# A change to a kernel

A Trainium2 kernel in raw Bass. Each change is traced through the code before it is run; then its result is given, and at the end why.

## The inputs

From the reference program:

~~~python
kernel_name = 'mk_adaln_ffn_d1_seqx_r4_4c2e21'
~~~

The reference program's inputs, by name, type and shape:

~~~text
x: float32 [8, 512, 256]
itok_B_0_6: int32 [8]
L0_cond_down_w: float32 [8, 256, 128]
L0_cond_down_b: float32 [8, 128]
L0_cond_up_w: float32 [8, 128, 256]
L0_cond_up_b: float32 [8, 256]
L0_cond_ln_g: float32 [8, 256]
L0_cond_ln_b: float32 [8, 256]
L0_ffn_w_gate: float32 [768, 256]
L0_ffn_w_up: float32 [768, 256]
L0_ffn_w_down: float32 [256, 768]
~~~

## The kernel

This version passes the check below.

~~~python
from contextlib import ExitStack
import concourse.bass as bass
from concourse import mybir
P = 128
F32 = mybir.dt.float32
I16 = mybir.dt.int16
I32 = mybir.dt.int32
ALU = mybir.AluOpType
ACT = mybir.ActivationFunctionType
AX = mybir.AxisListType
BLOCK = 32
W_QMAX = 7.0
A_QMAX = 32767.0
TINY = 1e-12
LN_EPS = 1e-5
SIG_STEPS = 65536.0
INT_ROUND = 1.5 * 2.0 ** 23
def adaln_ffn_kernel(nc, x, profile, down_w, down_b, up_w, up_b, ln_g, ln_b, w_gate, w_up, w_down, out):
    T, S, H = x.shape
    NPROF, _, K = down_w.shape
    I = w_gate.shape[0]
    Q = S // P
    HC, IC = H // P, I // P
    NPAIR = IC // 2
    TE = HC * S
    TI = IC * S
    HALF = TI // 2
    WN = HC * I
    KEEP = T // 2
    UPS_BESIDE_GATE, UMAX_BESIDE_GATE, SPREAD_H_AT, HABS_BESIDE_UP = 14, 4, 16, 7
    TOP_AT = 4
    ACT_BLOCKS = 3
    WARM = (7, 7, 8, 7, 14)
    assert S == 512 and K == P and IC % 2 == 0 and T % 4 == 0 and Q % 2 == 0
    x_t = x.rearrange("t (p q) h -> t p (q h)", q=Q)
    out_t = out.rearrange("t (p q) h -> t p (q h)", q=Q)
    spill = nc.dram_tensor("up_spill", [KEEP, P, TI], F32, kind="Internal").ap()
    with ExitStack() as ctx:
        def sb(name, shape, dt=F32):
            return ctx.enter_context(nc.sbuf_tensor(name, shape, dt))
        def sem(name):
            return ctx.enter_context(nc.semaphore(name))
        gbuf = sb("gbuf", [P, (T + 1) * TI])
        wgT = gbuf[:, 0:WN]
        CQ = T * TE
        UQ0 = CQ - HALF
        ubuf = sb("ubuf", [P, CQ + KEEP * TI])
        wuT = sb("wuT", [P, WN])
        wdT = sb("wdT", [P, WN])
        gint = sb("gint", [P, 2, HALF], I16)
        NPC = 1 + 2 * HC
        ids = sb("ids", [NPROF, T], I32)
        hot = sb("hot", [NPROF, T])
        prof_i = sb("prof_i", [NPROF, 1], I32)
        prof = sb("prof", [NPROF, 1])
        sc = sb("sc", [P, 32])
        mx = sb("mx", [P, 3 * T])
        mx2 = sb("mx2", [P, 2 * T + 1])
        top = sb("top", [P, T + 1])
        topi = sb("topi", [P, 1], I16)
        pm = sb("pm", [P, 2])
        row = sb("row", [1, 2])
        ones = sb("ones", [1, P])
        ident = sb("ident", [P, P])
        ps = ctx.enter_context(nc.psum_tensor("ps", [P, 8, 512], F32))
        h16 = gbuf[:, 0:T * TI].bitcast(I16)
        uq16 = ubuf[:, UQ0:UQ0 + T * HALF].bitcast(I16)
        def hq(t, half):
            return h16[:, bass.ds(2 * TI * t + HALF * half, HALF)]
        def habs(t):
            return h16[:, 2 * TI * t + TI:2 * TI * (t + 1)]
        def freed(t):
            return gbuf[:, TI * t + HALF:TI * (t + 1)]
        def gtile(t, half=None):
            o = TI * t + TI
            return gbuf[:, bass.ds(o, TI)] if half is None else gbuf[:, bass.ds(o + HALF * half, HALF)]
        def uslot(s):
            return ubuf[:, bass.ds(CQ + TI * s, TI)]
        at = [WN]
        def cut(buf, n):
            at[0] += n
            return buf[:, at[0] - n:at[0]]
        xs = [cut(gbuf, TE) for _ in range(T)]
        wd = [cut(gbuf, HC * K) for _ in range(T)]
        wu = [cut(gbuf, H) for _ in range(T)]
        bu = [cut(gbuf, H) for _ in range(T)]
        xT = [cut(gbuf, TE) for _ in range(2)]
        xb = [cut(gbuf, TE) for _ in range(2)]
        ys = [cut(gbuf, TE) for _ in range(2)]
        yn = [cut(gbuf, TE) for _ in range(2)]
        zT = [cut(gbuf, S) for _ in range(2)]
        prows = cut(gbuf, K + 2 * H)[0:NPROF, :]
        NB = WN // BLOCK
        wscale = cut(gbuf, 3 * 2 * NB).rearrange("p (m k n) -> p m k n", m=3, k=2)
        stats = cut(gbuf, 2 * Q * 6).rearrange("p (s q n) -> p s q n", s=2, q=Q)
        assert at[0] <= (T + 1) * TI
        at[0] = CQ
        wnat = [cut(ubuf, WN) for _ in range(3)]
        wdeq = [cut(ubuf, WN) for _ in range(3)]
        pcols = cut(ubuf, NPC * T).rearrange("p (n t) -> p n t", t=T)
        mv = cut(ubuf, 2 * Q * 2).rearrange("p (s q n) -> p s q n", s=2, q=Q)
        rstd, nmean, nmr = (cut(ubuf, 2 * Q).rearrange("p (s q) -> p s q", s=2) for _ in range(3))
        half_neg = cut(ubuf, Q)
        assert at[0] <= CQ + KEEP * TI
        assert HALF == WN
        turn16 = [wuT[:, :].bitcast(I16), gint[:, :, :].rearrange("p a n -> p (a n)")]
        oq32 = [ubuf[:, TI * s:TI * (s + 1)] for s in range(2)]
        xr = [freed(T - 4 + s)[:, 0:TE] for s in range(2)]
        ot = [freed(T - 2 + s)[:, 0:TE] for s in range(2)]
        assert 2 * TI <= UQ0 and TE <= HALF
        back = [[ubuf[:, 0:TI]], [ubuf[:, TI:2 * TI]], [freed(0), freed(1)], [freed(2), freed(3)]]
        assert T - KEEP == len(back)
        def pieces_of(t):
            if t >= KEEP:
                return back[t - KEEP]
            return [uslot(0)[:, HALF * h:HALF * (h + 1)] for h in range(2)] if t == 0 else [uslot(t)]
        ends = [sum(len(pieces_of(i)) for i in range(t + 1)) for t in range(T)]
        ids_in, prow_in = sem("ids_in"), sem("prow_in")
        x_in = [sem(f"x_in{t}") for t in range(T)]
        w_in = [sem(f"w_in{t}") for t in range(T)]
        wnat_in = [sem(f"wnat_in{m}") for m in range(3)]
        const_ok, hot_ok = sem("const_ok"), sem("hot_ok")
        pcol_ps, pcol_sb = sem("pcol_ps"), sem("pcol_sb")
        pow_ok, yn2_ok = sem("pow_ok"), sem("yn2_ok")
        xT_ps, xT_sb, z_ps, z_sb, y_ps, y_sb = (sem(n) for n in ("xT_ps", "xT_sb", "z_ps", "z_sb", "y_ps", "y_sb"))
        xb_ok, stat_ok, mv_ok, var_ok, rstd_ok, yn_ok = (sem(n) for n in ("xb_ok", "stat_ok", "mv_ok", "var_ok", "rstd_ok", "yn_ok"))
        c_ps, c_sb, cmax_ok = sem("c_ps"), sem("c_sb"), sem("cmax_ok")
        wamax_ok, wscale_ok, wwhole_ok, wint_ok, wdeq_ok, wT_ps, wT_sb = (
            sem(n) for n in ("wamax_ok", "wscale_ok", "wwhole_ok", "wint_ok", "wdeq_ok", "wT_ps", "wT_sb"))
        max_ok, maxT_ps, max_row, max_bc = (sem(n) for n in ("max_ok", "maxT_ps", "max_row", "max_bc"))
        calc = sem("calc")
        cround, cq_ok = sem("cround"), sem("cq_ok")
        pair_ps = sem("pair_ps")
        pair_sb = sem("pair_sb")
        gmax_ok, umax_ok = sem("gmax_ok"), sem("umax_ok")
        gtop_ok, top_ok, topi_ok, topsig_ok, neg_ok = (sem(n) for n in ("gtop_ok", "top_ok", "topi_ok", "topsig_ok", "neg_ok"))
        kg_ok, kh_ok, ku_ok = sem("kg_ok"), sem("kh_ok"), sem("ku_ok")
        gint_ok, sig_ok, sigq_ok, h_ok = (sem(n) for n in ("gint_ok", "sig_ok", "sigq_ok", "h_ok"))
        spilled = sem("spilled")
        reload = [sem(f"reload{i}") for i in range(T - KEEP)]
        hq_ok, habs_ok, uq_ok, uabs_ok, omax_ok = (sem(n) for n in ("hq_ok", "habs_ok", "uq_ok", "uabs_ok", "omax_ok"))
        oq16_ok, oq32_ok, o_ps, o_sb = (sem(n) for n in ("oq16_ok", "oq32_ok", "o_ps", "o_sb"))
        xr_in = [sem(f"xr_in{s}") for s in range(2)]
        stored = [sem(f"stored{s}") for s in range(2)]
        turns = [[(1, wuT, 0, 8, 6)], [(1, wuT, 8, 12, 6), (2, wdT, 0, 4, 7)], [(2, wdT, 4, 12, 6)]]
        NTURN = len(turns)
        assert IC * HC == 12
        S_C, INV_C, S_G, K_G, S_U, K_U, S_H, K_H, S_HU, S_O, K_O, S_GS, NS_G, TMP = range(14)
        def col(k):
            return sc[:, k:k + 1]
        ctx.enter_context(nc.allow_non_contiguous_dma(reason="rows of biases"))
        block = ctx.enter_context(nc.Block())
        @block.sync
        def _(sp):
            sp.dma_start(xs[0], x_t[0]).then_inc(x_in[0], 16)
            sp.dma_start(ids[:, :], profile.rearrange("(a t) -> a t", a=1).to_broadcast([NPROF, T])).then_inc(ids_in, 16)
            sp.dma_start(prows[:, 0:K], down_b).then_inc(prow_in, 16)
            sp.dma_start(prows[:, K:K + H], ln_g).then_inc(prow_in, 16)
            sp.dma_start(prows[:, K + H:K + 2 * H], ln_b).then_inc(prow_in, 16)
            sp.wait_ge(ids_in, 16)
            for t in range(T):
                r = sp.value_load(ids[0:1, t:t + 1], min_val=0, max_val=NPROF - 1)
                sp.dma_start(wd[t].rearrange("p (c k) -> p c k", c=HC),
                             down_w[bass.ds(r, 1), :, :].rearrange("a (c p) k -> p (a c) k", p=P)).then_inc(w_in[t], 16)
                sp.dma_start(wu[t], up_w[bass.ds(r, 1), :, :].rearrange("a k h -> k (a h)")).then_inc(w_in[t], 16)
                sp.dma_start(bu[t], up_b[bass.ds(r, 1), :].to_broadcast([P, H])).then_inc(w_in[t], 16)
                if t + 1 < T:
                    sp.dma_start(xs[t + 1], x_t[t + 1]).then_inc(x_in[t + 1], 16)
                for m, (after, w) in enumerate(((0, w_gate), (T - 2, w_up), (T - 1, w_down))):
                    if t == after:
                        sp.dma_start(wnat[m].rearrange("p (c k) -> p c k", k=w.shape[1]),
                                     w.rearrange("(c p) k -> p c k", p=P)).then_inc(wnat_in[m], 16)
            for n in range(KEEP):
                sp.wait_ge(pair_sb, 3 + NPAIR * (T + 1 + n))
                sp.dma_start(spill[n], uslot(n)).then_inc(spilled, 16)
                sp.wait_ge(spilled, 16 * n + 16)
            sp.wait_ge(pair_ps, 2 * T * NPAIR)
            for i, places in enumerate(back):
                if len(places) > 1:
                    sp.wait_ge(omax_ok, ends[2 * (i - 1) - 1])
                for k, place in enumerate(places):
                    n = TI // len(places)
                    sp.dma_start(place, spill[i][:, n * k:n * (k + 1)]).then_inc(reload[i], 16)
            sp.wait_ge(omax_ok, ends[T - 3])
            for s in range(2):
                sp.dma_start(xr[s], x_t[s]).then_inc(xr_in[s], 16)
            with sp.Fori(0, T // 2 - 1) as k:
                for s in range(2):
                    sp.wait_ge(o_sb, 2 * k + s + 1)
                    sp.wait_ge(omax_ok, ends[T - 1])
                    sp.dma_start(out_t[bass.ds(2 * k + s, 1)].rearrange("a p n -> p (a n)"), ot[s]).then_inc(stored[s], 16)
                    sp.dma_start(xr[s], x_t[bass.ds(2 * k + 2 + s, 1)].rearrange("a p n -> p (a n)")).then_inc(xr_in[s], 16)
            sp.wait_ge(o_sb, T - 1)
            sp.dma_start(out_t[T - 2], ot[0]).then_inc(stored[0], 16)
            for h in range(2):
                sp.wait_ge(o_sb, T + h)
                sp.dma_start(out_t[T - 1][:, S * h:S * (h + 1)], ot[1][:, S * h:S * (h + 1)]).then_inc(stored[1], 16)
            sp.wait_ge(stored[0], 16 * (T // 2))
            sp.wait_ge(stored[1], 16 * (T // 2 + 1))
        @block.gpsimd
        def _(pool):
            pool.memset(ones[:, :], 1.0).then_inc(const_ok, 1)
            pool.memset(ident[:, :], 0.0).then_inc(const_ok, 1)
            pool.wait_ge(const_ok, 2)
            pool.affine_select(out=ident[:, :], in_=ident[:, :], compare_op=ALU.not_equal, fill=1.0, base=0,
                               pattern=[[-1, P]], channel_multiplier=1).then_inc(const_ok, 1)
            pool.memset(half_neg[:, :], -0.5).then_inc(const_ok, 1)
            pool.iota(prof_i[:, :], pattern=[[0, 1]], base=0, channel_multiplier=1).then_inc(const_ok, 1)
            def add_bias(t):
                pool.wait_ge(x_in[t], 16)
                pool.wait_ge(w_in[t], 48)
                if t >= 2:
                    pool.wait_ge(y_sb, t - 1)
                pool.tensor_tensor(xb[t % 2].rearrange("p (q h) -> p q h", q=Q),
                                   xs[t].rearrange("p (q h) -> p q h", q=Q),
                                   bu[t].rearrange("p (a h) -> p a h", a=1).to_broadcast([P, Q, H]),
                                   ALU.add).then_inc(xb_ok, 1)
            def quantise_weight(m):
                pool.wait_ge(wscale_ok, m + 1)
                wide, fine = (v.rearrange("p (n b) -> p n b", b=BLOCK) for v in (wnat[m], wdeq[m]))
                s, inv = (wscale[:, m, k, :].rearrange("p (n a) -> p n a", a=1).to_broadcast([P, NB, BLOCK]) for k in (0, 1))
                pool.tensor_tensor(fine, wide, inv, ALU.mult).then_inc(wint_ok, 1)
                pool.wait_ge(wint_ok, 3 * m - 2)
                pool.tensor_scalar(wdeq[m], wdeq[m], 1.0, INT_ROUND, ALU.mult, ALU.add).then_inc(wint_ok, 1)
                pool.wait_ge(wint_ok, 3 * m - 1)
                pool.tensor_scalar(wdeq[m], wdeq[m], -INT_ROUND, 1.0, ALU.add, ALU.mult).then_inc(wint_ok, 1)
                pool.wait_ge(wint_ok, 3 * m)
                pool.tensor_tensor(fine, fine, s, ALU.mult).then_inc(wdeq_ok, 1)
            add_bias(0)
            add_bias(1)
            for t in range(T):
                pool.wait_ge(var_ok, t + 1)
                pool.tensor_tensor(rstd[:, t % 2, :], rstd[:, t % 2, :], half_neg[:, :], ALU.pow).then_inc(pow_ok, 1)
                pool.wait_ge(pow_ok, t + 1)
                pool.tensor_tensor(nmr[:, t % 2, :], nmean[:, t % 2, :], rstd[:, t % 2, :], ALU.mult).then_inc(rstd_ok, 1)
                if t + 2 < T:
                    add_bias(t + 2)
            quantise_weight(1)
            quantise_weight(2)
            pool.wait_ge(kg_ok, 1)
            for g in range(2 * T):
                if g >= 2:
                    pool.wait_ge(h_ok, g - 1)
                pool.tensor_scalar(gint[:, g % 2, :], gtile(g // 2, g % 2), col(K_G), -1.0, ALU.mult, ALU.mult)\
                    .then_inc(gint_ok, 1)
                if g == TOP_AT:
                    pool.wait_ge(top_ok, 1)
                    pool.tensor_scalar(topi[:, :], top[:, T:T + 1], col(K_G), -1.0, ALU.mult, ALU.mult).then_inc(topi_ok, 1)
            pool.wait_ge(kh_ok, 1)
            for t in range(T):
                if t:
                    pool.wait_ge(hq_ok, t)
                    pool.wait_ge(habs_ok, t)
                pool.tensor_scalar(h16[:, 2 * TI * t:2 * TI * t + TI], gtile(t), col(K_H), -1.0, ALU.mult, ALU.mult)\
                    .then_inc(hq_ok, 1)
            pool.wait_ge(ku_ok, 1)
            done = 0
            for t in range(T):
                if t >= KEEP:
                    pool.wait_ge(reload[t - KEEP], 16 * len(back[t - KEEP]))
                if t:
                    pool.wait_ge(uq_ok, done)
                    pool.wait_ge(uabs_ok, done)
                at_ = 0
                for src in pieces_of(t):
                    n = src.shape[1]
                    pool.tensor_scalar(uq16[:, TI * t + at_:TI * t + at_ + n], src, col(K_U), 1.0, ALU.mult, ALU.mult)\
                        .then_inc(uq_ok, 1)
                    at_ += n
                    done += 1
        @block.scalar
        def _(act):
            def copy_xT(t):
                act.wait_ge(xT_ps, t + 1)
                if t >= 2:
                    act.wait_ge(z_ps, t - 1)
                act.activation(xT[t % 2], ps[:, 0:HC, :], ACT.Copy).then_inc(xT_sb, 1)
            def relu_z(t):
                act.wait_ge(z_ps, t + 1)
                if t >= 2:
                    act.wait_ge(y_ps, t - 1)
                act.activation(zT[t % 2], ps[:, 2, :], ACT.Relu, bias=pcols[:, 0, t:t + 1]).then_inc(z_sb, 1)
            def scale_c(t):
                act.wait_ge(c_ps, t + 1)
                for c in range(HC):
                    act.activation(ubuf[:, TE * t + S * c:TE * t + S * (c + 1)], ps[:, 5 + c, :], ACT.Identity,
                                   scale=pcols[:, 1 + c, t:t + 1], bias=pcols[:, 1 + HC + c, t:t + 1]).then_inc(c_sb, 1)
            copy_xT(0)
            act.wait_ge(pcol_ps, 1)
            act.activation(pcols[:, :, :], ps[:, 7, 0:NPC * T].rearrange("p (n t) -> p n t", t=T), ACT.Copy).then_inc(pcol_sb, 1)
            act.wait_ge(pcol_sb, 1)
            def normalise(t, blocks):
                act.wait_ge(rstd_ok, t + 1)
                if t >= 2:
                    act.wait_ge(c_ps, t - 1)
                for q in blocks:
                    ins = act.activation(yn[t % 2][:, H * q:H * (q + 1)], ys[t % 2][:, H * q:H * (q + 1)], ACT.Identity,
                                         scale=rstd[:, t % 2, q:q + 1], bias=nmr[:, t % 2, q:q + 1])
                ins.then_inc(yn_ok, 1)
            for t in range(T):
                relu_z(t)
                if t >= 2:
                    scale_c(t - 2)
                if t + 1 < T:
                    copy_xT(t + 1)
                if t >= 1:
                    normalise(t - 1, range(ACT_BLOCKS))
            scale_c(T - 2)
            normalise(T - 1, range(Q // 2))
            scale_c(T - 1)
            def copy_weights(r):
                act.wait_ge(wT_ps, r + 2)
                for _, wT, lo, hi, bank in turns[r]:
                    banks = (hi - lo) // 4
                    act.activation(wT[:, P * lo:P * hi], ps[:, bank:bank + banks, :].rearrange("p b n -> p (b n)"),
                                   ACT.Copy).then_inc(wT_sb, 1)
            def copy_gate(t):
                for q in range(NPAIR):
                    act.wait_ge(pair_ps, NPAIR * t + q + 1)
                    act.wait_ge(max_bc, 1)
                    act.activation(gbuf[:, bass.ds(TI + TI * t + 2 * S * q, 2 * S)], ps[:, 2 * q:2 * q + 2, :],
                                   ACT.Copy).then_inc(pair_sb, 1)
            act.wait_ge(wT_ps, 1)
            for b in range(NPAIR):
                act.activation(wgT[:, 4 * P * b:4 * P * (b + 1)], ps[:, b, :], ACT.Copy).then_inc(pair_sb, 1)
            with act.Fori(0, T - NTURN) as t:
                copy_gate(t)
            for r in range(NTURN):
                copy_weights(r)
                copy_gate(T - NTURN + r)
            def copy_up(n):
                k, q = n // NPAIR, n % NPAIR
                act.wait_ge(pair_ps, NPAIR * T + n + 1)
                if k >= KEEP and q == 0:
                    act.wait_ge(spilled, 16 * (k - KEEP + 1))
                    act.wait_ge(umax_ok, NPAIR * (k - KEEP + 1))
                o = CQ + TI * (k % KEEP) + 2 * S * q
                act.activation(ubuf[:, o:o + 2 * S], ps[:, 2 * q:2 * q + 2, :], ACT.Copy).then_inc(pair_sb, 1)
            def gate_sigmoid(g):
                act.wait_ge(gint_ok, g + 1)
                if g == 0:
                    act.wait_ge(neg_ok, 1)
                if g == 2 * T - 2:
                    act.wait_ge(gtop_ok, T)
                act.activation(gtile(g // 2, g % 2), gint[:, g % 2, :], ACT.Sigmoid, scale=col(NS_G)).then_inc(sig_ok, 1)
            def abs_h(t):
                if t == 0:
                    act.wait_ge(kh_ok, 1)
                else:
                    act.wait_ge(hq_ok, t)
                    act.wait_ge(habs_ok, t)
                act.activation(habs(t), gtile(t), ACT.Abs, scale=col(K_H)).then_inc(habs_ok, 1)
            ups = 0
            for g in range(2 * T):
                while ups < (g + 1) * UPS_BESIDE_GATE // (2 * T):
                    copy_up(ups)
                    ups += 1
                gate_sigmoid(g)
                if g == TOP_AT:
                    act.wait_ge(topi_ok, 1)
                    act.activation(top[:, T:T + 1], topi[:, :], ACT.Sigmoid, scale=col(NS_G)).then_inc(topsig_ok, 1)
            heads = 0
            while ups < T * NPAIR:
                copy_up(ups)
                ups += 1
                if T * NPAIR - HABS_BESIDE_UP <= ups < T * NPAIR:
                    abs_h(heads)
                    heads += 1
            act.wait_ge(ku_ok, 1)
            for t in range(T):
                if t >= KEEP:
                    act.wait_ge(reload[t - KEEP], 16 * len(back[t - KEEP]))
                if t >= 2:
                    act.wait_ge(omax_ok, ends[t - 2])
                at_ = 0
                for src in pieces_of(t):
                    n = src.shape[1]
                    act.activation(turn16[t % 2][:, at_:at_ + n], src, ACT.Abs, scale=col(K_U)).then_inc(uabs_ok, 1)
                    at_ += n
                if t >= 1 and heads < T:
                    abs_h(heads)
                    heads += 1
            def widen(k, s):
                o, i = (v.rearrange("p (j n) -> p j n", j=IC) for v in (oq32[s], turn16[s]))
                for q in range(Q):
                    act.wait_ge(oq16_ok, 2 * Q * k + Q * s + q + 1)
                    act.activation(o[:, :, P * q:P * (q + 1)], i[:, :, P * q:P * (q + 1)], ACT.Copy).then_inc(oq32_ok, 1)
            for s in range(2):
                widen(0, s)
            with act.Fori(1, T // 2) as k:
                for s in range(2):
                    act.wait_ge(o_ps, 4 * k + 2 * s - 2)
                    widen(k, s)
        @block.vector
        def _(dve):
            count = [0]
            def small(ins):
                count[0] += 1
                ins.then_inc(calc, 1)
                dve.wait_ge(calc, count[0])
            def reduce_abs(o, i):
                return dve.tensor_reduce(o, i, AX.X, ALU.max, apply_absolute_value=True)
            rounds = [0]
            def global_max(sources):
                rounds[0] += 1
                for k, s in enumerate(sources):
                    small(dve.reduce_max(pm[:, k:k + 1], s, AX.X))
                dve.sem_inc(max_ok, 1)
                dve.wait_ge(maxT_ps, rounds[0])
                n = len(sources)
                dve.tensor_reduce(row[:, 0:n], ps[0:1, 7, 0:n * P].rearrange("a (n p) -> a n p", p=P), AX.X,
                                  ALU.max).then_inc(max_row, 1)
                dve.wait_ge(max_bc, rounds[0])
                return [ps[:, 7, 256 + k:257 + k] for k in range(n)]
            def scale_factor(maximum, unit, s_, k_, last=None):
                small(dve.tensor_scalar(col(TMP), maximum, col(unit), 1.0 / A_QMAX, ALU.mult, ALU.mult))
                small(dve.tensor_scalar(col(s_), col(TMP), TINY, None, ALU.max))
                small(dve.reciprocal(col(TMP), col(s_)))
                ins = dve.tensor_scalar(col(k_), col(TMP), col(unit), None, ALU.mult)
                if last is None:
                    small(ins)
                else:
                    ins.then_inc(last, 1)
            dve.wait_ge(const_ok, 5)
            dve.wait_ge(ids_in, 16)
            small(dve.tensor_copy(prof[:, :], prof_i[:, :]))
            dve.tensor_scalar(hot[:, :], ids[:, :], prof[:, 0:1], None, ALU.is_equal).then_inc(hot_ok, 1)
            def weight_scales(m):
                dve.wait_ge(wnat_in[m], 16)
                reduce_abs(wscale[:, m, 1, :], wnat[m].rearrange("p (n b) -> p n b", b=BLOCK)).then_inc(wamax_ok, 1)
                dve.wait_ge(wamax_ok, m + 1)
                small(dve.tensor_scalar(wscale[:, m, 0, :], wscale[:, m, 1, :], 1.0 / W_QMAX, TINY, ALU.mult, ALU.max))
                dve.reciprocal(wscale[:, m, 1, :], wscale[:, m, 0, :]).then_inc(wscale_ok, 1)
            def gate_weights(step):
                wide, whole, fine = (v.rearrange("p (n b) -> p n b", b=BLOCK) for v in (wnat[0], gint[:, 0, :], wdeq[0]))
                ws, winv = (wscale[:, 0, k, :].rearrange("p (n a) -> p n a", a=1).to_broadcast([P, NB, BLOCK]) for k in (0, 1))
                if step == 0:
                    weight_scales(0)
                if step == 1:
                    dve.wait_ge(wscale_ok, 1)
                    dve.tensor_tensor(whole, wide, winv, ALU.mult).then_inc(wwhole_ok, 1)
                if step == 2:
                    dve.wait_ge(wwhole_ok, 1)
                    dve.tensor_tensor(fine, whole, ws, ALU.mult).then_inc(wdeq_ok, 1)
            def normalise(t, blocks):
                s = t % 2
                dve.wait_ge(rstd_ok, t + 1)
                if t >= 2:
                    dve.wait_ge(c_ps, t - 1)
                for q in blocks:
                    ins = dve.tensor_scalar(yn[s][:, H * q:H * (q + 1)], ys[s][:, H * q:H * (q + 1)],
                                            mv[:, s, q, 0:1], rstd[:, s, q:q + 1], ALU.subtract, ALU.mult)
                ins.then_inc(yn2_ok, 1)
            def take_cmax(t):
                dve.wait_ge(c_sb, HC * (t + 1))
                reduce_abs(mx[:, t:t + 1], ubuf[:, TE * t:TE * (t + 1)]).then_inc(cmax_ok, 1)
            for t in range(T):
                s = t % 2
                dve.wait_ge(y_ps, t + 1)
                dve.wait_ge(xb_ok, t + 1)
                if t >= 2:
                    dve.wait_ge(yn_ok, t - 1)
                    dve.wait_ge(yn2_ok, t - 1)
                dve.tensor_tensor(ys[s], ps[:, 3:5, :].rearrange("p a n -> p (a n)"), xb[s], ALU.add).then_inc(y_sb, 1)
                dve.wait_ge(y_sb, t + 1)
                for q in range(Q):
                    dve.bn_stats(stats[:, s, q, :], ys[s][:, H * q:H * (q + 1)]).then_inc(stat_ok, 1)
                for q in range(Q):
                    dve.wait_ge(stat_ok, Q * t + q + 1)
                    ins = dve.bn_aggr(mv[:, s, q, :], stats[:, s, q, :])
                ins.then_inc(mv_ok, 1)
                dve.wait_ge(mv_ok, t + 1)
                dve.tensor_scalar(nmean[:, s, :], mv[:, s, :, 0], -1.0, None, ALU.mult)
                dve.tensor_scalar(rstd[:, s, :], mv[:, s, :, 1], LN_EPS, None, ALU.add).then_inc(var_ok, 1)
                gate_weights(t)
                if t >= 3:
                    take_cmax(t - 3)
                if t < T - 1:
                    normalise(t, range(ACT_BLOCKS, Q))
            normalise(T - 1, range(Q // 2, Q))
            for t in range(T - 3, T - 1):
                take_cmax(t)
            for c in range(HC):
                dve.wait_ge(c_sb, HC * (T - 1) + c + 1)
                reduce_abs(mx[:, T - 1 + c:T + c], ubuf[:, TE * (T - 1) + S * c:TE * (T - 1) + S * (c + 1)])\
                    .then_inc(cmax_ok, 1)
            dve.wait_ge(cmax_ok, T - 1 + HC)
            cmax, = global_max([mx[:, 0:T - 1 + HC]])
            small(dve.tensor_scalar(col(S_C), cmax, 1.0 / A_QMAX, TINY, ALU.mult, ALU.max))
            small(dve.reciprocal(col(INV_C), col(S_C)))
            with dve.Fori(0, T) as t:
                ct = ubuf[:, bass.ds(TE * t, TE)]
                dve.tensor_scalar(ct, ct, col(INV_C), INT_ROUND, ALU.mult, ALU.add).then_inc(cround, 1)
                dve.wait_ge(cround, t + 1)
                dve.tensor_scalar(ct, ct, INT_ROUND, None, ALU.subtract).then_inc(cq_ok, 1)
            for m in (1, 2):
                weight_scales(m)
            def take_gmax(t):
                for q in range(NPAIR):
                    dve.wait_ge(pair_sb, 3 + NPAIR * t + q + 1)
                    reduce_abs(mx[:, bass.ds(NPAIR * t + q, 1)],
                               gbuf[:, bass.ds(TI + TI * t + 2 * S * q, 2 * S)]).then_inc(gmax_ok, 1)
            def take_top(t):
                dve.reduce_max(top[:, bass.ds(t, 1)], gtile(t), AX.X).then_inc(gtop_ok, 1)
            with dve.Fori(0, T - 1) as t:
                take_gmax(t)
                take_top(t)
            take_gmax(T - 1)
            dve.wait_ge(gmax_ok, NPAIR * T)
            gmax, = global_max([mx[:, 0:NPAIR * T]])
            scale_factor(gmax, S_C, S_G, K_G, kg_ok)
            dve.tensor_scalar(col(NS_G), col(S_G), -1.0, None, ALU.mult).then_inc(neg_ok, 1)
            take_top(T - 1)
            dve.wait_ge(gtop_ok, T)
            dve.reduce_max(top[:, T:T + 1], top[:, 0:T], AX.X).then_inc(top_ok, 1)
            def take_umax(n):
                k, q = n // NPAIR, n % NPAIR
                dve.wait_ge(pair_sb, 3 + NPAIR * T + n + 1)
                o = CQ + TI * (k % KEEP) + 2 * S * q
                reduce_abs(mx[:, n:n + 1], ubuf[:, o:o + 2 * S]).then_inc(umax_ok, 1)
            taken = 0
            for g in range(2 * T):
                gt = gtile(g // 2, g % 2)
                dve.wait_ge(sig_ok, g + 1)
                dve.tensor_scalar(gt.bitcast(I32), gt, SIG_STEPS, SIG_STEPS - 1.0, ALU.mult, ALU.min).then_inc(sigq_ok, 1)
                dve.wait_ge(sigq_ok, g + 1)
                dve.tensor_tensor_reduce(out=gt, in0=gt.bitcast(I32), in1=gint[:, g % 2, :], scale=1.0, scalar=0.0,
                                         op0=ALU.mult, op1=ALU.max, accum_out=mx2[:, g:g + 1]).then_inc(h_ok, 1)
                while taken < g * UMAX_BESIDE_GATE // (2 * T - 1):
                    take_umax(taken)
                    taken += 1
                if g == TOP_AT:
                    dve.wait_ge(topsig_ok, 1)
                    small(dve.tensor_scalar(top[:, 0:1].bitcast(I32), top[:, T:T + 1], SIG_STEPS, SIG_STEPS - 1.0, ALU.mult, ALU.min))
                    small(dve.scalar_tensor_tensor(mx2[:, 2 * T:2 * T + 1], top[:, 0:1].bitcast(I32), -1.0, topi[:, :],
                                                   ALU.mult, ALU.mult))
                    small(dve.tensor_scalar(col(S_GS), col(S_G), 1.0 / SIG_STEPS, None, ALU.mult))
            dve.wait_ge(h_ok, 2 * T)
            hmax, = global_max([mx2[:, 0:2 * T + 1]])
            scale_factor(hmax, S_GS, S_H, K_H, kh_ok)
            for n in range(taken, NPAIR * T):
                take_umax(n)
            dve.wait_ge(umax_ok, NPAIR * T)
            umax, = global_max([mx[:, 0:NPAIR * T]])
            scale_factor(umax, S_C, S_U, K_U, ku_ok)
            for t in range(T):
                at_ = 0
                for k, src in enumerate(pieces_of(t)):
                    done, n = ends[t] - len(pieces_of(t)) + k, src.shape[1]
                    dve.wait_ge(habs_ok, t + 1)
                    dve.wait_ge(uabs_ok, done + 1)
                    if done:
                        dve.wait_ge(omax_ok, done)
                    dve.tensor_tensor_reduce(out=ps[:, 0:IC, :].rearrange("p b n -> p (b n)")[:, 0:n],
                                             in0=habs(t)[:, at_:at_ + n], in1=turn16[t % 2][:, at_:at_ + n],
                                             scale=1.0, scalar=0.0, op0=ALU.mult, op1=ALU.max,
                                             accum_out=mx2[:, done:done + 1]).then_inc(omax_ok, 1)
                    at_ += n
            dve.wait_ge(omax_ok, ends[T - 1])
            small(dve.tensor_scalar(col(S_HU), col(S_H), col(S_U), None, ALU.mult))
            omax, = global_max([mx2[:, 0:ends[T - 1]]])
            scale_factor(omax, S_HU, S_O, K_O)
            def round_product(t, s):
                a, b = h16[:, bass.ds(2 * TI * t, TI)], uq16[:, bass.ds(TI * t, TI)]
                for q in range(Q):
                    o, i, j = (v.rearrange("p (j n) -> p j n", j=IC)[:, :, P * q:P * (q + 1)] for v in (turn16[s], a, b))
                    dve.scalar_tensor_tensor(o, i, col(K_O), j, ALU.mult, ALU.mult).then_inc(oq16_ok, 1)
            def add_residual(k, s, wait_stored=True):
                t = 2 * k + s
                dve.wait_ge(o_ps, 2 * t + 2)
                dve.wait_ge(xr_in[s], 16 * k + 16)
                if wait_stored:
                    dve.wait_ge(stored[s], 16 * k)
                dve.scalar_tensor_tensor(ot[s], ps[:, 2 * s:2 * s + 2, :].rearrange("p a n -> p (a n)"), col(S_O),
                                         xr[s], ALU.mult, ALU.add).then_inc(o_sb, 1)
            dve.wait_ge(hq_ok, T)
            dve.wait_ge(uq_ok, ends[T - 1])
            for s in range(2):
                round_product(s, s)
            for s in range(2):
                dve.wait_ge(oq32_ok, Q * (s + 1))
                round_product(2 + s, s)
                add_residual(0, s, wait_stored=False)
            with dve.Fori(1, T // 2 - 1) as k:
                for s in range(2):
                    dve.wait_ge(oq32_ok, 2 * Q * k + Q * (s + 1))
                    round_product(2 * k + 2 + s, s)
                    add_residual(k, s)
            add_residual(T // 2 - 1, 0)
            for h in range(2):
                dve.wait_ge(o_ps, 2 * T - 1 + h)
                dve.wait_ge(xr_in[1], 16 * (T // 2))
                dve.wait_ge(stored[1], 16 * (T // 2 - 1))
                dve.scalar_tensor_tensor(ot[1][:, S * h:S * (h + 1)], ps[:, 2 + h, :], col(S_O), xr[1][:, S * h:S * (h + 1)],
                                         ALU.mult, ALU.add).then_inc(o_sb, 1)
        @block.tensor
        def _(pe):
            def keep_clock(n, bank=6):
                for k in range(n):
                    pe.matmul(ps[:, bank, 0:P], ident[:, :], ident[:, :], start=k == 0, stop=k == n - 1)
            pe.wait_ge(const_ok, 5)
            keep_clock(WARM[0])
            def transpose_x(t):
                pe.wait_ge(x_in[t], 16)
                if t >= 1:
                    pe.wait_ge(xT_sb, t)
                for c in range(HC):
                    for q in range(Q):
                        ins = pe.transpose(ps[:, c, P * q:P * (q + 1)], xs[t][:, H * q + P * c:H * q + P * (c + 1)], ident[:, :])
                ins.then_inc(xT_ps, 1)
            def project_down(t):
                pe.wait_ge(w_in[t], 48)
                pe.wait_ge(xT_sb, t + 1)
                if t >= 1:
                    pe.wait_ge(z_sb, t)
                for c in range(HC):
                    ins = pe.matmul(ps[:, 2, :], wd[t][:, K * c:K * (c + 1)], xT[t % 2][:, S * c:S * (c + 1)],
                                    start=c == 0, stop=c == HC - 1)
                ins.then_inc(z_ps, 1)
            def project_up(t):
                pe.wait_ge(z_sb, t + 1)
                if t >= 1:
                    pe.wait_ge(y_sb, t)
                for q in range(Q):
                    ins = pe.matmul(ps[:, 3 + q // 2, H * (q % 2):H * (q % 2 + 1)], zT[t % 2][:, P * q:P * (q + 1)],
                                    wu[t], start=True, stop=True)
                ins.then_inc(y_ps, 1)
            def transpose_y(t):
                pe.wait_ge(yn_ok, t + 1)
                pe.wait_ge(yn2_ok, t + 1)
                if t >= 1:
                    pe.wait_ge(c_sb, HC * t)
                for c in range(HC):
                    for q in range(Q):
                        ins = pe.transpose(ps[:, 5 + c, P * q:P * (q + 1)], yn[t % 2][:, H * q + P * c:H * q + P * (c + 1)], ident[:, :])
                ins.then_inc(c_ps, 1)
            transpose_x(0)
            pe.wait_ge(prow_in, 48)
            pe.wait_ge(hot_ok, 1)
            for n in range(NPC):
                ins = pe.matmul(ps[:, 7, T * n:T * (n + 1)], prows[:, P * n:P * (n + 1)], hot[:, :], start=True, stop=True)
            ins.then_inc(pcol_ps, 1)
            for t in range(T):
                project_down(t)
                if t >= 2:
                    transpose_y(t - 2)
                if t + 1 < T:
                    transpose_x(t + 1)
                project_up(t)
            transpose_y(T - 2)
            def turn_weight(m, lo, hi, bank):
                pe.wait_ge(wdeq_ok, m + 1)
                for n in range(lo, hi):
                    if m < 2:
                        c, j = n // IC, n % IC
                        src = wdeq[m][:, H * j + P * c:H * j + P * (c + 1)]
                    else:
                        j, c = n // HC, n % HC
                        src = wdeq[m][:, I * c + P * j:I * c + P * (j + 1)]
                    ins = pe.transpose(ps[:, bank + (n - lo) // 4, P * ((n - lo) % 4):P * ((n - lo) % 4 + 1)], src, ident[:, :])
                return ins
            turn_weight(0, 0, IC * HC, 0).then_inc(wT_ps, 1)
            keep_clock(WARM[1], bank=7)
            transpose_y(T - 1)
            rounds = [0]
            def spread_max(n):
                rounds[0] += 1
                pe.wait_ge(max_ok, rounds[0])
                for k in range(n):
                    ins = pe.transpose(ps[0:1, 7, P * k:P * (k + 1)], pm[:, k:k + 1], ident[:, :])
                ins.then_inc(maxT_ps, 1)
                pe.wait_ge(max_row, rounds[0])
                pe.matmul(ps[:, 7, 256:256 + n], ones[:, :], row[:, 0:n], start=True, stop=True).then_inc(max_bc, 1)
            spread_max(1)
            keep_clock(WARM[2])
            pe.wait_ge(pair_sb, 3)
            def project(wT, position, counted, pairs=range(NPAIR)):
                for q in pairs:
                    pe.wait_ge(pair_sb, NPAIR * counted + q + 1)
                    for j in (2 * q, 2 * q + 1):
                        for c in range(HC):
                            ins = pe.matmul(ps[:, j, :], wT[:, I * c + P * j:I * c + P * (j + 1)],
                                            ubuf[:, bass.ds(TE * position + S * c, S)], start=c == 0, stop=c == HC - 1)
                    ins.then_inc(pair_ps, 1)
            with pe.Fori(0, T - NTURN) as t:
                pe.wait_ge(cq_ok, t + 1)
                project(wgT, t, t)
            copied = 0
            for r in range(NTURN):
                if r:
                    pe.wait_ge(wT_sb, copied)
                for m, _, lo, hi, bank in turns[r]:
                    ins = turn_weight(m, lo, hi, bank)
                    copied += 1
                ins.then_inc(wT_ps, 1)
                pe.wait_ge(cq_ok, T - NTURN + r + 1)
                project(wgT, T - NTURN + r, T - NTURN + r)
            pe.wait_ge(wT_sb, copied)
            project(wuT, KEEP, T, range(1))
            spread_max(1)
            project(wuT, KEEP, T, range(1, NPAIR))
            with pe.Fori(1, KEEP) as n:
                project(wuT, KEEP + n, T + n)
            at_h, some = divmod(SPREAD_H_AT - NPAIR * KEEP, NPAIR)
            with pe.Fori(0, at_h) as n:
                project(wuT, n, T + KEEP + n)
            project(wuT, at_h, T + KEEP + at_h, range(some))
            spread_max(1)
            project(wuT, at_h, T + KEEP + at_h, range(some, NPAIR))
            with pe.Fori(at_h + 1, KEEP) as n:
                project(wuT, n, T + KEEP + n)
            spread_max(1)
            pe.wait_ge(omax_ok, ends[T - 2])
            keep_clock(WARM[3])
            spread_max(1)
            keep_clock(WARM[4])
            def project_out(k, s):
                for q in range(Q):
                    pe.wait_ge(oq32_ok, 2 * Q * k + Q * s + q + 1)
                    for j in range(IC):
                        ins = pe.matmul(ps[:, 2 * s + q // 2, H * (q % 2):H * (q % 2 + 1)],
                                        oq32[s][:, S * j + P * q:S * j + P * (q + 1)],
                                        wdT[:, H * j:H * (j + 1)], start=j == 0, stop=j == IC - 1)
                    if q % 2:
                        ins.then_inc(o_ps, 1)
            pe.wait_ge(pair_sb, 3 + 2 * T * NPAIR)
            for s in range(2):
                project_out(0, s)
            with pe.Fori(1, T // 2) as k:
                for s in range(2):
                    pe.wait_ge(o_sb, 2 * k + s - 1)
                    project_out(k, s)
_INS = ["x", "itok_B_0_6", "L0_cond_down_w", "L0_cond_down_b", "L0_cond_up_w", "L0_cond_up_b", "L0_cond_ln_g",
        "L0_cond_ln_b", "L0_ffn_w_gate", "L0_ffn_w_up", "L0_ffn_w_down"]
def kernel(**inputs):
    import numpy as np
    import concourse.bacc as bacc
    from concourse import mybir as mb
    from concourse.bass_utils import run_bass_kernel_spmd
    nc = bacc.Bacc("TRN2", target_bir_lowering=False, num_devices=1)
    arrays, args = {}, []
    for name in _INS:
        a = np.ascontiguousarray(inputs[name])
        arrays[f"in_{name}"] = a
        args.append(nc.dram_tensor(f"in_{name}", a.shape, mb.dt.from_np(a.dtype), kind="ExternalInput").ap())
    shape = inputs["x"].shape
    args.append(nc.dram_tensor("out_0", shape, mb.dt.float32, kind="ExternalOutput").ap())
    adaln_ffn_kernel(nc, *args)
    r = run_bass_kernel_spmd(nc, [arrays], core_ids=[0])
    return r.results[0]["out_0"]
~~~

## The check

Each version is built for the chip and then run in the instruction-level simulator with its race detector on. The run must end, and the outputs must be finite and agree with the reference within bounds. A version can fail by a data race, a semaphore race, a deadlock, NaN or inf, wrong values, a read of memory that it has not written, or a refusal by the build. The simulator fills memory that was never written with NaN and refuses most reads of bytes that still belong to an earlier tile.

## Change 1, to the kernel above

~~~diff
--- before.py
+++ after.py
@@ -27,7 +27,7 @@
     HALF = TI // 2
     WN = HC * I
     KEEP = T // 2
-    UPS_BESIDE_GATE, UMAX_BESIDE_GATE, SPREAD_H_AT, HABS_BESIDE_UP = 14, 4, 16, 7
+    UPS_BESIDE_GATE, UMAX_BESIDE_GATE, SPREAD_H_AT, HABS_BESIDE_UP = 14, 4, 18, 6
     TOP_AT = 4
     ACT_BLOCKS = 3
     WARM = (7, 7, 8, 7, 14)
~~~

### Trace

1. Single hunk, one line of constants. `SPREAD_H_AT` goes 16→18: it moves the third `spread_max(1)` in the PE stream (PSUM bank 7, `max_ok`, `maxT_ps`, `max_row`, `max_bc`) among the up-projections (banks 0-5, `pair_sb`, `pair_ps`). `HABS_BESIDE_UP` goes 7→6: it moves `abs_h` calls on ACT (`gbuf`, `habs_ok`, `hq_ok`, `kh_ok`).

2. Sizes. `IC * HC == 12` and `HALF == WN` give 256·IC = 1536, so IC=6, HC=2, NPAIR=3. `T - KEEP == len(back)` = 4 gives T=8, KEEP=4. TI=3072, HALF=1536, CQ=8192, UQ0=6656.

3. PE structure. `divmod(18-12, 3)` is (2, 0); formerly (1, 1). The new stream is `Fori(0, 2)`, an empty `project(..., range(0))`, the spread, `project(..., range(0, 3))`, then `Fori(3, 4)`. With the empty range, `ins` is touched only inside the loop, so nothing is undefined and nothing is emitted. Positions 0, 1, 2, 3 each run once, and `T + KEEP + n` takes 12, 13, 14, 15. A single-trip `Fori` is an ordinary range. Total pairs remain 24.

4. Can PE reach the spread before hmax is needed by anything it waits for? Up pair n waits `pair_sb >= 24 + n + 1`; the semaphore reads 3+24+copies, so pair n needs n-2 up copies. Pair 17, the last before the spread, needs 42, meaning 15 copies (0..14). ACT makes `(g+1)*14//16` copies beside the sigmoids: 14 at g=15. That is one short.

5. The missing copy is the first of `while ups < T * NPAIR`, right after `gate_sigmoid(15)`. `copy_up(14)`: k=4, q=2, so the `spilled`/`umax_ok` wait is skipped; it needs `pair_ps >= 39`, i.e. pair 14, which needed only 12 copies. `abs_h` is not reached yet, since ups becomes 15, below 18. Thus copy 14 runs without hmax and `pair_sb` reaches 42. The following copy 15 (k=5, q=0) needs `umax_ok >= 6`; DVE has only 4 beside the gate, so it blocks until after hmax. Pair 18 would need copy 15, but pair 18 lies after the spread. The margin is exactly zero, yet there is no cycle.

6. Do the gate-time copies still move? Copy 12 is issued before sigmoid 14 (15·14//16=13) and wants `umax_ok >= 3`; DVE has taken 3 at g=12 (48//15). `spilled >= 16` needs `pair_sb` 30, three copies. Both are met before sigmoid 14.

7. Spread itself: `max_ok >= 3` comes after `h_ok` 16, which needs only Pool, ACT sigmoids and DVE. Bank 7 is untouched by banks 0-5; the previous round's readers in `scale_factor` precede it on DVE through `small` waits and the `max_ok` increment. No bank conflict arises.

8. ACT: `18 <= ups < 24` gives `abs_h(0..5)` after copies 17..22. `abs_h(0)` waits `kh_ok`, set after hmax without needing copy 15 or later. Copies 15-17 come before it and need `umax_ok` 6; DVE supplies this after `kh_ok` from copies already made. Copy 18 needs 9, from copies 6-8, and copy 21 needs 12. No wait points forward.

9. Later heads: 6 at t=1, 7 at t=2. `abs_h(6)` needs `hq_ok` 6: Pool's `hq(5)`, gated by `habs_ok` 5. `abs_h(7)` needs `hq_ok` 7, from `hq(6)`, gated by `habs_ok` 6. At t=2 ACT first waits `omax_ok` ends[0]=2; product 0 needs `habs_ok` 1 and `uabs_ok` 2. All are available.

10. Does delaying Pool matter? `hq(7)` waits `habs_ok` 7, now given at t=1 after `uabs` of t=1; `uq` writes come after that. ACT never waits `uq_ok`, so there is no loop. `uq(1)` writes 8192..9728, over uslot 0, and waits `uabs_ok` 2.

11. Could a reload overwrite data for the later `abs_h(7)`? It reads gbuf 24576..27648 and writes `habs(7)`. `freed(0..3)` ends at 12288. `xr` uses freed(4), freed(5) after ends[5], and `ot` uses freed(6), freed(7) after product 7, which waits `habs_ok` 8. `abs_h(7)` overwrites half of gtile(6) after `hq_ok` 7 and `habs_ok` 7, so both readers are finished.

12. Forecast: both constants shift timing only. The riskiest point is pair 17 before the hmax spread, closed by `if k >= KEEP and q == 0`, which lets copy 14 through. No semaphore gains a second incrementer, and no operand changes shape. A pass is expected.

Verdict before the run: it passes the check (chance of passing: 95 in 100).

### Result

The version passed the check.

## Why change 1 passed

A near version deadlocked:

~~~text
DeadlockException: Deadlock detected!
simulate(): machine quiescent with 52 timeline(s) still parked — deadlock:
  core 0 I-1282: parked on SemWait { wait: SyncWait { sync_type: semaphore, id: 169, ant_name: Some("sig_ok"), wait_mode: sem_ge_imm, wait_value: Some(15), wait_reg: None }, receive_overhead_ns: 7 }
  core 0 I-2124: parked on SemWait { wait: SyncWait { sync_type: semaphore, id: 157, ant_name: Some("pair_sb"), wait_mode: sem_ge_imm, wait_value: Some(40), wait_reg: None }, receive_overhead_ns: 29 }
[cut]
~~~

From that version to this one:

~~~diff
--- before.py
+++ after.py
@@ -28,5 +28,5 @@
     WN = HC * I
     KEEP = T // 2
-    UPS_BESIDE_GATE, UMAX_BESIDE_GATE, SPREAD_H_AT, HABS_BESIDE_UP = 14, 3, 17, 8
+    UPS_BESIDE_GATE, UMAX_BESIDE_GATE, SPREAD_H_AT, HABS_BESIDE_UP = 14, 4, 18, 6
     TOP_AT = 4
     ACT_BLOCKS = 3
~~~

The change moves only the hmax `spread_max(1)` and the `abs_h` calls. With 18, PE issues up pairs 0 to 17 before that spread. Pair 17 waits for `pair_sb` 42 = 27 + 15, so it needs up copies 0 to 14. Copies 0 to 13 are issued beside the sigmoids. Copy 14 has k=4, q=2, so `if k >= KEEP and q == 0` is false and it does not wait on hmax. Copy 15 would need `umax_ok` 6, but no pair before the spread needs it. Later, `abs_h(0)` waits only for `kh_ok`, which follows hmax.

The near version shows the other tight wait. ACT issues copy 12 before sigmoid 14 and there waits for `umax_ok` 3. With `UMAX_BESIDE_GATE` 3, `g * 3 // 15` reaches 3 only at g=15, yet DVE at g=14 waits for sigmoid 14: the message's `sig_ok` 15. PE's pair 15 waits for copy 12: `pair_sb` 40. With 4, 48 // 15 gives 3 at g=12, before that wait. The cut message does not print ACT's wait; the code gives it.

The deciding rule is from the code: an engine's wait must be met by work that does not stand behind it.

The trace in hindsight. Step 5 decided it: copy 14 passes without hmax, and copy 15 is needed only after the spread. Step 6 found the wait that the near version breaks and counted it correctly (3 taken at g=12).

Step 7 is false in "needs only Pool, ACT sigmoids and DVE": sigmoid 14 stands behind copy 12 on ACT, so `h_ok` 16 also depends on PE through `pair_ps` and on SP through `spilled`. Step 6 had already covered `spilled` and `umax_ok`; the conclusion stands, since copies 12 and 13 need only pairs 12 and 13, which need 10 and 11 copies.

The result settles the zero margin of step 5 and the later `abs_h` order in the simulator; the chip was not run.

To carry over. When a constant moves a reduction's spread or interleaved copies between engine streams, count for the last item before the move point how many copies it needs, and check that each `umax_ok` wait among them is met by reductions DVE takes before it depends on ACT's later sigmoids or on a spread that stands behind that item on PE.
